# A change to a kernel

A Trainium2 kernel in raw Bass. Each change is traced through the code before it is run; then its result is given, and at the end why.

## The inputs

From the reference program:

~~~python
kernel_name = 'mk_gnn_ffn_d1_gnn_r8_b8a4d5'
~~~

The reference program's inputs, by name, type and shape:

~~~text
x: float32 [1250, 768]
src: int32 [41250]
dst: int32 [41250]
L0_gnn_W1: float32 [768, 768]
L0_gnn_att_src1: float32 [768]
L0_gnn_att_dst1: float32 [768]
L0_gnn_b1: float32 [768]
L0_gnn_W2: float32 [768, 768]
L0_gnn_att_src2: float32 [768]
L0_gnn_att_dst2: float32 [768]
L0_gnn_b2: float32 [768]
L0_ffn_Wqkv: float32 [768, 2304]
L0_ffn_Wproj: float32 [768, 768]
L0_ffn_Wrouter: float32 [768, 8]
L0_ffn_W1: float32 [8, 768, 384]
L0_ffn_W2: float32 [8, 384, 768]
L0_ffn_ln1_g: float32 [768]
L0_ffn_ln1_b: float32 [768]
L0_ffn_ln2_g: float32 [768]
L0_ffn_ln2_b: float32 [768]
~~~

## The kernel

This version passes the check below. Parts that the changes do not touch are left out, as marked.

~~~python
import numpy as np
import concourse.bass as bass
from concourse import mybir
from contextlib import ExitStack
N = 1250
P = 125
T = N // P
D = 768
KD = D // 128
HALF = D // 2
EDGES = 41250
H = 12
HD = D // H
# ... lines 14 to 33 left out
class Order:
    def __init__(self, eng, sem):
        self.eng, self.sem, self.base, self.turn, self.n = eng, sem, 0, 0, 0
    def did(self, ins):
        ins.then_inc(self.sem, 1)
        self.n += 1
    def wait(self):
        self.eng.wait_ge(self.sem, self.turn + (self.base + self.n))
# ... lines 42 to 46 left out
def build(nc, x, src, dst, gw1, gas1, gad1, gb1, gw2, gas2, gad2, gb2,
          wqkv, wproj, wrouter, w1, w2, ln1g, ln1b, ln2g, ln2b, out):
# ... lines 49 to 59 left out
    def put(name, shape, dt, at=None):
        n = int(np.prod(shape[1:])) * size[dt]
        n = (n + 31) // 32 * 32
        if at is None:
            at = top[0]
            top[0] += n
        put.end = at + n
        assert base + put.end <= nc.sbuf_usable_end, (name, put.end)
        return nc.alloc_sbuf_tensor_at(name, shape, dt, offset=base + at)
# ... lines 69 to 85 left out
    whi = put("whi", [128, KD, D], f32r)
    wlo = put("wlo", [128, KD, D], f32r)
# ... lines 88 to 98 left out
    wst = put("wst", [128, 2, D], f32)
# ... lines 100 to 126 left out
    q2 = put("q2", [128, 2, N], f32r, at=put.end)
    kst = put("kst", [128, 2, N], f32r, at=put.end)
    k2 = put("k2", [128, 2, N], f32r, at=put.end)
    raw = put("raw", [128, 2, N], f32, at=put.end)
    wqhi = put("wqhi", [128, 2, KD, 128], f32r, at=put.end)
    wqlo = put("wqlo", [128, 2, KD, 128], f32r, at=put.end)
    wqst = put("wqst", [128, 2, KD, 128], f32, at=put.end)
    prob = put("prob", [P, 3, 2 * GQ], f32, at=put.end)
    prhi = put("prhi", [P, RING, 2 * GQ], f32r, at=put.end)
    prlo = put("prlo", [P, RING, 2 * GQ], f32r, at=put.end)
    vhi = put("vhi", [P, 2, T, 128], f32r, at=put.end)
    vlo = put("vlo", [P, 2, T, HD], f32r, at=put.end)
# ... lines 139 to 145 stand in the diff
    wphi = put("wphi", [128, KD, D], f32r, at=XT)
    wplo = put("wplo", [128, KD, D], f32r, at=put.end)
    oxhi = put("oxhi", [128, 2, D - 18], f32r, at=put.end)
    oxlo = put("oxlo", [128, 2, D - 18], f32r, at=put.end)
    wpst = put("wpst", [128, 2, D], f32, at=put.end)
    assert put.end <= VAT
    yhi = put("yhi", [128, KD, N], f32r, at=VAT)
    acc = put("acc", [P, T, D], f32, at=HEADS)
    XT2 = put.end
    ylo = put("ylo", [128, KD, N], f32r, at=XT2)
# ... lines 156 to 182 left out
    with ctx:
        ps = ctx.enter_context(nc.psum_tensor("ps", [128, 8 * BANK], f32))
        sems = {}
        def sem(name):
            if name not in sems:
                sems[name] = ctx.enter_context(nc.semaphore(name))
            return sems[name]
# ... lines 190 to 200 left out
        def enter(eng, name, phase, others=ENGINES):
            for o in others:
                if o != name:
                    eng.wait_ge(sem(f"left_{o}"), phase)
# ... lines 205 to 208 left out
        def load_split_sp(sp, n, dram, stage):
            for k in range(KD):
                if k >= 2:
                    sp.wait_ge(sem("w_lo"), KD * n + k - 1)
                sp.dma_start(stage[:, k % 2, :], dram[k * 128:(k + 1) * 128, :]).then_inc(sem(f"w_in{k % 2}"), 16)
        def split_act(act, n, stage, hi, chunks=range(KD)):
            for k in chunks:
                act.wait_ge(sem(f"w_in{k % 2}"), 16 * (KD // 2 * n + k // 2 + 1))
                act.activation(hi[:, k, :], stage[:, k % 2, :], ACT.Copy).then_inc(sem("w_hi"), 1)
        def split_pool(pool, n, stage, hi, lo, chunks=range(KD)):
            for k in chunks:
                pool.wait_ge(sem("w_hi"), KD * n + k + 1)
                pool.tensor_tensor(lo[:, k, :], stage[:, k % 2, :], hi[:, k, :].bitcast(f32), ALU.subtract)\
                    .then_inc(sem("w_lo"), 1)
        def gemm_pe(pe, n, source, ready, hi, lo, whi_, wlo_):
            def transposes(t, u):
                if source is None:
# ... lines 226 to 243 left out
            with pe.Fori(0, T // 2 - 1) as i:
# ... lines 245 to 251 left out
        def gemm_hi(act, n, hi, t, u):
            act.wait_ge(sem("tile_raw"), t + (T * n + 3))
            act.wait_ge(sem("tile_y"), t + (T * n + 1))
            act.activation(halves(hi[:, u, :]), two(2 * u, 128, 3 * P), ACT.Copy).then_inc(sem("tile_hi"), 1)
        def gemm_lo(dve, n, hi, lo, t, u):
            dve.wait_ge(sem("tile_hi"), t + (T * n + 1))
            dve.tensor_tensor(halves(lo[:, u, :]), two(2 * u, 128, 3 * P), halves(hi[:, u, :]).bitcast(f32),
                              ALU.subtract).then_inc(sem("tile_lo"), 1)
        def ring_sp(sp, n, dram, ring):
            with sp.Fori(0, T // 2) as i:
# ... lines 262 to 265 left out
        def scores_dve(dve, n, i, u):
# ... lines 267 to 274 left out
            dve.tensor_tensor(halves(hlo[:, ds(t, 1), :].rearrange("p o d -> p (o d)")), y,
                              halves(hhi[:, ds(t, 1), :].rearrange("p o d -> p (o d)")).bitcast(f32), ALU.subtract)\
                .then_inc(sem("tile_yfree"), 1)
        def scores_act(act, n, i, u):
            t = 2 * i + u
            act.wait_ge(sem("tile_y"), t + (T * n + 3))
            act.activation(halves(hhi[:, ds(t, 1), :].rearrange("p o d -> p (o d)")), two(4 + 2 * u, P, HALF), ACT.Copy)\
                .then_inc(sem("tile_yhi"), 1)
        def h_phase_dve(dve, n):
            gemm_lo(dve, n, txhi, txlo, 0, 0)
            with dve.Fori(0, T // 2 - 1) as i:
# ... lines 286 to 292 left out
        def h_phase_act(act, n, row=None):
# ... lines 294 to 297 left out
            with act.Fori(0, T // 2 - 1) as i:
# ... lines 299 to 314 left out
        def agg_pe(pe, n):
# ... lines 316 to 332 left out
                                     ptlo[:, u, s * P:(s + 1) * P], hhi[:, s, h * HALF:(h + 1) * HALF],
                                     hlo[:, s, h * HALF:(h + 1) * HALF], s == 0, s == T - 1)
                last.then_inc(sem("agg_sum"), 1)
            transposes(0, 0)
            with pe.Fori(0, T // 2 - 1) as i:
                transposes(2 * i + 1, 1)
                sums(2 * i, 0)
                transposes(2 * i + 2, 0)
                sums(2 * i + 1, 1)
# ... lines 342 to 356 stand in the diff
                    extra(k, k % 2)
            if extra:
                with pool.Fori(0, (T - 4) // 2) as i:
                    for v in range(2):
                        extra(2 * i + (4 + v), v)
        def agg_steps(eng, step, order=None, per=0):
            for k in range(3):
                step(k, k)
            with eng.Fori(0, (T - 6) // 2) as i:
# ... lines 366 to 373 left out
        def agg_act(act, n, extra=None):
            act.wait_ge(sem("agg_esb_raw"), n + 1)
            act.activation(halves(esb[:, 0:1000]), two(0, P, 500), ACT.Copy).then_inc(sem("agg_esb"), 1)
            act.activation(esb[:, 1000:N], bank(2, P, 250), ACT.Copy).then_inc(sem("agg_esb"), 1)
            act.wait_ge(sem("agg_esb"), 2 * n + 2)
            def sloped(t, u):
                act.wait_ge(sem("agg_raw"), t + (T * n + 1))
                act.activation(lg2[:, u, :], esb[:, :], ACT.Identity, scale=SLOPE, bias=ed02[:, ds(t, 1)])\
                    .then_inc(sem("agg_sl"), 1)
            def exponential(t, u):
                act.wait_ge(sem("agg_l"), t + (T * n + 1))
                act.activation(lg2[:, u, :], lg2[:, u, :], ACT.Exp, bias=zsum[:, u, 0:1]).then_inc(sem("agg_e"), 1)
            def higher(t, u):
                act.wait_ge(sem("agg_raw"), t + (T * n + 3))
                act.wait_ge(sem("agg_sum"), t + (T * n + 1))
                act.activation(halves(pthi[:, u, 0:1000]), two(0, P, 500), ACT.Copy).then_inc(sem("agg_hi"), 1)
                act.activation(pthi[:, u, 1000:N], bank(2, P, 250), ACT.Copy).then_inc(sem("agg_hi"), 1)
            def step(s, k):
                u = k % 2
                if k < T:
                    higher(s, u)
                if k + 1 < T:
                    exponential(s + 1, 1 - u)
                if k + 2 < T:
                    sloped(s + 2, u)
                if extra:
                    extra(s, k)
            sloped(0, 0)
            sloped(1, 1)
            exponential(0, 0)
            agg_steps(act, step)
        def agg_dve(dve, order, n, per, before, finish, after):
            def maximum(t, u):
                dve.wait_ge(sem("agg_cand"), t + (T * n + 1))
                order.did(dve.tensor_reduce(zsum[:, u, 2:3], cand[:, :], AX.X, ALU.max))
                order.wait()
                dve.sem_inc(sem("agg_maxed"), 1)
                order.did(dve.tensor_scalar(zsum[:, u, 3:4], zsum[:, u, 2:3], ed[:, ds(t, 1)], -1.0, ALU.add, ALU.mult))
                order.wait()
                dve.scalar_tensor_tensor(zsum[:, u, 0:1], zsum[:, u, 3:4], SLOPE, zsum[:, u, 3:4], ALU.mult, ALU.min)\
                    .then_inc(sem("agg_m"), 1)
# ... lines 415 to 424 left out
            def lower(t, u):
                dve.wait_ge(sem("agg_hi"), 2 * t + (2 * T * n + 2))
                dve.tensor_tensor(halves(ptlo[:, u, 0:1000]), two(0, P, 500), halves(pthi[:, u, 0:1000]).bitcast(f32), ALU.subtract)
                dve.tensor_tensor(ptlo[:, u, 1000:N], bank(2, P, 250), pthi[:, u, 1000:N].bitcast(f32), ALU.subtract)\
                    .then_inc(sem("agg_lo"), 1)
            def ending(t, u):
                order.did(dve.reciprocal(zsum[:, u, 5:6], wsum[:, ds(t, 1)]))
                dve.wait_ge(sem("agg_sum"), t + (T * n + 3))
                order.wait()
                finish(t, u)
            def step(s, k):
# ... lines 436 to 445 left out
                if k + 3 < T:
                    maximum(s + 3, 1 - u)
                after(s, k)
            maximum(0, 0)
            leaky(0, 0)
            maximum(1, 1)
            leaky(1, 1)
            weigh(0, 0)
            maximum(2, 0)
            dve.wait_ge(sem("agg_w"), T * n + 1)
            agg_steps(dve, step, order, per)
# ... lines 457 to 464 stand in the diff
        def by_pool(j):
            return j % 5 in (0, 4)
        def wait_lo(eng, p, e, j):
            n = UNITS * e + j
            pool = by_pool(j)
            each = sum(by_pool(k) == pool for k in range(PAIR))
            count = sum(by_pool(k) == pool for k in range(n + 1)) - sum(by_pool(k) == pool for k in range(n + 1, 0))
            eng.wait_ge(sem("pr_lo_pool" if pool else "pr_lo"), each * p + (count + 3))
        def attention_pe(pe):
# ... lines 474 to 490 left out
            def rough(p, e, t):
                if t == 0:
                    pe.wait_ge(sem("q_lo"), 2 * p + e + 1)
                    pe.wait_ge(sem("kst_set"), 2 * p + e + 1)
                    pe.wait_ge(sem("raw_set"), 6 * p + 6)
                    if e == 1:
                        pe.wait_ge(sem("m_set"), 4 * p + 2)
                else:
                    pe.wait_ge(sem("max"), 20 * p + 10 * e + t)
                for c, (a, b) in enumerate(((0, 512), (512, 1024), (1024, N))):
                    last = pe.matmul(bank(c, P, b - a), qst[:, e, t * P:(t + 1) * P],
                                     kst[:, e, a:b], start=True, stop=True)
                last.then_inc(sem("rough"), 1)
# ... lines 504 to 509 left out
            def scores(p, e, j):
# ... lines 511 to 513 left out
                for z in range(2):
# ... lines 515 to 518 left out
                    last = pe.matmul(o, k2[:, e, kt * P:(kt + 1) * P], q2[:, e, g * GQ:(g + 1) * GQ],
                                     start=False, stop=True)
                last.then_inc(sem("st"), 1)
            def weighted(p, e, j):
# ... lines 523 to 530 left out
                for z in range(2):
                    kt = 2 * kp + z
                    hi, lo = prhi[:, r, z * GQ:(z + 1) * GQ], prlo[:, r, z * GQ:(z + 1) * GQ]
                    pe.matmul(ps[:, b:b + GQ], vhi[:, e, kt, :], hi, start=kt == 0, stop=False)
                    pe.matmul(ps[0:HD, b:b + GQ], vlo[:, e, kt, :], hi, start=False, stop=False)
                    last = pe.matmul(ps[:, b:b + GQ], vhi[:, e, kt, :], lo, start=False, stop=kt == T - 1)
                last.then_inc(sem("pv"), 1)
            def start(p, e, between=lambda j: None):
                pe.wait_ge(sem("m_set"), 4 * p + (2 * e + 2))
                pe.wait_ge(sem("qk_split"), 2 * p + (e + 1))
                pe.wait_ge(sem("q2_set"), 2 * p + (e + 1))
                for j in range(LAG):
                    scores(p, e, j)
                    between(j)
            def head(p, e, other):
# ... lines 546 to 554 stand in the diff
                    weighted(p, e, j)
            def pair(p, last):
                head(p, 0, (p, 1))
                if not last:
                    project(p + 1, lambda: tail(p, 0), lambda: start(p, 1))
                    head(p, 1, (p + 1, 0))
                    start(p + 1, 0, lambda j: weighted(p, 1, UNITS - LAG + j))
                else:
# ... lines 563 to 569 stand in the diff
            maxima(0, 0)
            start(0, 0)
            with pe.Fori(0, H // 2 - 1) as p:
                pair(p, False)
            pair(H // 2 - 1, True)
        def attention_act(act):
            def split_qk(p):
                act.wait_ge(sem("wq_in"), 32 * p + 32)
                if not isinstance(p, int):
                    act.wait_ge(sem("qk_raw"), 6 * p)
                act.activation(wqhi[:, :, :, :].rearrange("p m k c -> p (m k c)"),
                               wqst[:, :, :, :].rearrange("p m k c -> p (m k c)"), ACT.Copy).then_inc(sem("wq_hi"), 1)
            def set_raw(p, chunks=range(6)):
                if not isinstance(p, int) and chunks[0] == 0:
                    act.wait_ge(sem("qk_split"), 2 * p)
                for j in chunks:
# ... lines 586 to 588 left out
                    act.activation(raw[:, m, at:at + n], bank(c, 128, n), ACT.Copy).then_inc(sem("raw_set"), 1)
            def set_k(p, e):
                r = 64 * e
                act.wait_ge(sem("raw_set"), 6 * p + 6)
                act.wait_ge(sem("q_hi"), 2 * p + e + 1)
                act.activation(kst[64 - r:128 - r, e, :], raw[r:r + 64, 1, :], ACT.Copy).then_inc(sem("kst_set"), 1)
            def set_q(p, e):
                r = 64 * e
                act.activation(q2[r:r + 64, e, :], qst[r:r + 64, e, :].bitcast(f32), ACT.Copy).then_inc(sem("q2_set"), 1)
            def set_m(p, e):
                r = 64 * (1 - e)
                act.wait_ge(sem("m_raw"), 2 * p + e + 1)
                act.activation(halves(q2[r:r + 1, e, 0:1000]), two(0, 1, 500), ACT.Copy).then_inc(sem("m_set"), 1)
                act.activation(q2[r:r + 1, e, 1000:N], bank(2, 1, 250), ACT.Copy).then_inc(sem("m_set"), 1)
            def exps(p, e, between):
                for j in range(UNITS):
                    n = UNITS * e + j
                    act.wait_ge(sem("st"), PAIR * p + (n + 1))
                    act.wait_ge(sem("pv"), PAIR * p + (n + 1 + PV0 - RING))
                    act.activation(prhi[:, n % RING, :], bank(3 + n % 3, P, 2 * GQ), ACT.Exp, scale=float(HD) ** -0.5)
                    wait_lo(act, p, e, j - place(e, j)[1])
                    act.activation(prob[:, n % 3, :], bank(3 + n % 3, P, 2 * GQ), ACT.Exp, scale=float(HD) ** -0.5)\
                        .then_inc(sem("exp"), 1)
# ... lines 612 to 623 stand in the diff
                exps(p, 0, steps)
                if not last:
                    set_raw(p + 1, range(5))
                exps(p, 1, more)
            act.sem_inc(sem("exp"), 3)
            split_qk(0)
            set_raw(0)
            set_k(0, 0)
            set_q(0, 0)
            set_m(0, 0)
            with act.Fori(0, H // 2 - 1) as p:
                pair(p, False)
            pair(H // 2 - 1, True)
        def lower(eng, p, e, j, done):
# ... lines 638 to 641 left out
            eng.tensor_tensor(prlo[:, n % RING, :], prob[:, n % 3, :], prhi[:, n % RING, :].bitcast(f32), ALU.subtract)\
                .then_inc(sem(done), 1)
        def attention_dve(dve, order):
            dve.sem_inc(sem("o_row"), 2)
            dve.sem_inc(sem("pr_lo"), 3)
            dve.wait_ge(sem("heads_clear"), 1)
            def split(p, e, step):
                r = 64 * e
                if step == 0:
                    dve.wait_ge(sem("raw_set"), 6 * p + 6)
                    if not isinstance(p, int) or p > 0:
                        dve.wait_ge(sem("st"), PAIR * p + (UNITS * e - UNITS))
                    dve.tensor_copy(qst[r:r + 64, e, :], raw[r:r + 64, 0, :]).then_inc(sem("q_hi"), 1)
                elif step == 1:
                    dve.tensor_copy(kst[r:r + 64, e, :], raw[r:r + 64, 1, :]).then_inc(sem("k_hi"), 1)
                elif step == 2:
                    dve.wait_ge(sem("q_hi"), 2 * p + e + 1)
                    dve.tensor_tensor(qst[64 - r:128 - r, e, :], raw[r:r + 64, 0, :], qst[r:r + 64, e, :].bitcast(f32),
                                      ALU.subtract).then_inc(sem("q_lo"), 1)
                else:
                    dve.wait_ge(sem("k_hi"), 2 * p + e + 1)
                    dve.tensor_tensor(k2[r:r + 64, e, :], raw[r:r + 64, 1, :], kst[r:r + 64, e, :].bitcast(f32),
                                      ALU.subtract).then_inc(sem("qk_split"), 1)
            def maximum(p, e, t):
                dve.wait_ge(sem("rough"), 20 * p + (10 * e + t + 1))
                dve.tensor_reduce(mcol[:, e, t:t + 1], ps[0:P, 0:N], AX.X, ALU.max, negate=True).then_inc(sem("max"), 1)
            def outputs(p, e, g):
                slot = (NG * e + g) % 2
                dve.wait_ge(sem("pv"), PAIR * p + (UNITS * e + 5 * g + 5 + PV0))
                if e == g == 0:
                    dve.wait_ge(sem("v_set"), 2 * p + 2)
                b = (6 + slot) * BANK
                order.did(dve.reciprocal(rz[:, slot, :], ps[HD:2 * HD, b:b + GQ]))
                order.wait()
                dve.tensor_tensor(outt[64 * e:64 * e + HD, ds(p, 1), g * GQ:(g + 1) * GQ].rearrange("c o q -> c (o q)"),
# ... lines 677 to 691 stand in the diff
            def pair(p, last):
                head(p, 0, (p, 1))
                head(p, 1, None if last else (p + 1, 0))
            for step in range(4):
                split(0, 0, step)
            for t in range(T):
                maximum(0, 0, t)
            with dve.Fori(0, H // 2 - 1) as p:
                order.loop(p, 2 * NG)
                pair(p, False)
            order.end(H // 2 - 1)
            pair(H // 2 - 1, True)
        def experts_pe(pe):
# ... lines 705 to 727 left out
            with pe.Fori(0, NE) as e:
# ... lines 729 to 732 left out
        PH_EDGES, PH_H1, PH_G1, PH_H2, PH_G2, PH_V, PH_ATT, PH_O, PH_T, PH_R = range(1, 11)
        @block.sync
        def _(sp):
# ... lines 736 to 740 left out
                sp.dma_start(eraw[full:full + 1, a, 2, 0:EDGES % 128],
                             e[(256 + full) * 128:EDGES].rearrange("(p k) -> p k", p=1)).then_inc(sem("edges_in"), 16)
            load_split_sp(sp, 0, gw1, wst)
            for g in range(2):
                sp.dma_start(xall[:, 5 * g:5 * g + 5, :], x_t[:, 5 * g:5 * g + 5, :]).then_inc(sem(f"x_in{g}"), 16)
            sp.dma_start(att[:, 0, :], bcast(gas1)).then_inc(sem("att_in"), 16)
            sp.dma_start(att[:, 1, :], bcast(gad1)).then_inc(sem("att_in"), 16)
            sp.dma_start(brow[:, :], bcast(gb1)).then_inc(sem("brow_in"), 16)
            leave(sp, "sync")
            leave(sp, "sync")
# ... lines 751 to 756 stand in the diff
                for u in range(2):
# ... lines 758 to 764 stand in the diff
            leave(sp, "sync")
            ring_sp(sp, 1, hid_d, tin)
            leave(sp, "sync")
            enter(sp, "sync", PH_H2)
            sp.dma_start(lnrow[:, 0, :], bcast(ln1g)).then_inc(sem("lnrow_in"), 16)
            sp.dma_start(lnrow[:, 1, :], bcast(ln1b)).then_inc(sem("lnrow_in"), 16)
            for u in range(2):
                for n in ("x1", "xa", "xn"):
                    sp.sem_inc(sem(f"{n}_out{u}"), 16)
                sp.dma_start(xres[:, u, :], x_t[:, u, :]).then_inc(sem(f"xres_in{u}"), 16)
            def g2_rows(t, u, more):
                if more:
                    sp.wait_ge(sem("xres_free"), t + 1)
                    sp.dma_start(xres[:, u, :], x_t[:, ds(t + 2, 1), :]).then_inc(sem(f"xres_in{u}"), 16)
                for n, dram, buf in (("x1", x1_d, tin), ("xa", xa_d, xab), ("xn", xn_d, xnb)):
                    sp.wait_ge(sem(f"{n}_row"), t + 1)
                    sp.dma_start(dram.rearrange("(t p) d -> p t d", p=P)[:, ds(t, 1), :], buf[:, u, :])\
                        .then_inc(sem(f"{n}_out{u}"), 16)
# ... lines 783 to 788 stand in the diff
                for n in ("x1", "xa", "xn"):
# ... lines 790 to 796 stand in the diff
            def load_qk(p):
                sp.wait_ge(sem("wq_lo"), p + 1)
                for m in range(2):
                    sp.dma_start(wqst[:, m, :, :], wqkv.rearrange("(k r) c -> r k c", r=128)[:, :, ds(m * D + p * 128, 128)])\
                        .then_inc(sem("wq_in"), 16)
            load_qk(0)
            with sp.Fori(0, H // 2 - 1) as p:
                load_qk(p + 1)
            sp.wait_ge(sem("qk_raw"), 6 * (H // 2))
            load_split_sp(sp, 3, wproj, wpst)
# ... lines 807 to 810 left out
            with sp.Fori(0, T // 2) as i:
# ... lines 812 to 833 left out
            with sp.Fori(0, NE - 1) as e:
# ... lines 835 to 841 left out
        def _(pool):
# ... lines 843 to 852 left out
                if start < end:
                    order.did(pool.memset(lohi[:, 0, start:end], float(P * j)))
                start, end = STRIDE * j, (STRIDE * (j + 1) if j < T - 1 else ECOLS)
                order.did(pool.memset(lohi[:, 1, start:end], float(P * (j + 1))))
            order.wait()
            order.did(pool.affine_select(out=ident[:, :], in_=ident[:, :], compare_op=ALU.not_equal, fill=1.0,
                                         base=0, pattern=[[-1, 128]], channel_multiplier=1))
            order.wait()
            pool.sem_inc(sem("consts"), 1)
            split_pool(pool, 0, wst, whi, wlo)
# ... lines 863 to 870 stand in the diff
            def affine(t, u):
                pool.wait_ge(sem("xn_normed"), t + 1)
                pool.tensor_tensor(xnb[:, u, :], xnb[:, u, :], lnrow[:, 0, :], ALU.mult).then_inc(sem("xn_scaled"), 1)
                pool.wait_ge(sem("xn_scaled"), t + 1)
                pool.tensor_tensor(xnb[:, u, :], xnb[:, u, :], lnrow[:, 1, :], ALU.add).then_inc(sem("xn_row"), 1)
            pool.wait_ge(sem("lnrow_in"), 32)
# ... lines 877 to 883 stand in the diff
                    if part == "hi":
                        pool.wait_ge(sem("tile_hi"), t + (2 * T + 1))
                    else:
                        pool.wait_ge(sem("tile_lo"), t + (2 * T + 3))
                    alone(pool)
                    last = pool.tensor_copy(big[:, :, ds(t * P, P)], tile[:, u, :].rearrange("p (k c) -> p k c", k=KD))
                last.then_inc(sem("v_copied"), 1)
            with pool.Fori(0, T // 2) as i:
                whole(2 * i, 0)
# ... lines 893 to 906 stand in the diff
                pool.tensor_tensor(wqlo[:, :, :, :], wqst[:, :, :, :], wqhi[:, :, :, :].bitcast(f32), ALU.subtract)\
                    .then_inc(sem("wq_lo"), 1)
            def set_v(p, e, part):
                values = val[:, ds(p, 1), :, HD * e:HD * (e + 1)].rearrange("p o t c -> p (o t) c")
                if part == 0:
                    pool.wait_ge(sem("pv"), PAIR * p + (UNITS * e - UNITS + PV0))
                    alone(pool)
                    pool.tensor_copy(vhi[:, e, :, 0:HD], values).then_inc(sem("v_hi"), 1)
                else:
                    pool.wait_ge(sem("v_hi"), 2 * p + (e + 1))
                    alone(pool)
                    pool.tensor_tensor(vlo[:, e, :, :], values, vhi[:, e, :, 0:HD].bitcast(f32), ALU.subtract)\
                        .then_inc(sem("v_set"), 1)
            def head(p, e, steps):
                for j in range(UNITS):
                    if by_pool(j):
                        lower(pool, p, e, j, "pr_lo_pool")
                    if j in steps:
# ... lines 925 to 930 stand in the diff
                head(p, 0, {0: lambda: set_v(p, 1, 0), 5: lambda: set_v(p, 1, 1), 10: lambda: split_qk(p + 1)})
                head(p, 1, {0: lambda: set_v(p + 1, 0, 0), 5: lambda: set_v(p + 1, 0, 1)})
            steps, more = {0: lambda: set_v(H // 2 - 1, 1, 0), 5: lambda: set_v(H // 2 - 1, 1, 1)}, {}
            for k in range(KD):
                (steps, more)[k // 3][5 * (k % 3) + 10] = lambda k=k: split_pool(pool, 3, wpst, wphi, wplo, (k,))
            head(H // 2 - 1, 0, steps)
            head(H // 2 - 1, 1, more)
            leave(pool, "gpsimd")
            enter(pool, "gpsimd", PH_ATT)
# ... lines 940 to 953 left out
            with pool.Fori(0, T // 2) as i:
# ... lines 955 to 960 left out
            def split_w(n, e, st, hi, lo):
                pool.wait_ge(sem(f"{n}_hi"), e + 1)
                pool.tensor_tensor(lo[:, :, :], st[:, :, :], hi[:, :, :].bitcast(f32), ALU.subtract)\
# ... lines 964 to 970 left out
            with pool.Fori(0, NE - 1) as e:
# ... lines 972 to 975 left out
        def _(pe):
# ... lines 977 to 992 left out
            def count_edges(steps):
                turns = steps // 8
                with pe.Fori(0, T // 2) as jj:
                    for v in range(2):
                        pe.wait_ge(sem("block_read"), 2 * jj + v + 1)
                        def turn(r, first, last):
                            for u in range(8):
                                pe.wait_ge(sem("oh_ready"), (2 * jj + v) * steps + r * 8 + (u + 1))
# ... lines 1001 to 1006 left out
                        with pe.Fori(1, turns - 1) as r:
                            turn(r, False, False)
                        turn(turns - 1, False, True)
                        pe.wait_ge(sem("oh_free"), (2 * jj + v + 1) * steps + 8)
# ... lines 1011 to 1019 left out
            pe.wait_ge(sem("w_lo"), KD * 1)
            gemm_pe(pe, 0, lambda t, u: tin[:, u, :], ready_x, txhi, txlo, whi, wlo)
# ... lines 1022 to 1026 left out
            pe.wait_ge(sem("w_lo"), KD * 2)
# ... lines 1028 to 1031 left out
            gemm_pe(pe, 1, lambda t, u: tin[:, u, :], slot_ready(0), txhi, txlo, whi, wlo)
# ... lines 1033 to 1036 left out
            enter(pe, "tensor", PH_G2)
            pe.wait_ge(sem("w_lo"), KD * 3)
            gemm_pe(pe, 2, lambda t, u: vtin[:, u, :], slot_ready(1), vxhi, vxlo, wvhi, wvlo)
# ... lines 1040 to 1044 left out
            pe.wait_ge(sem("w_lo"), KD * 4)
# ... lines 1046 to 1071 left out
        def _(act):
            split_act(act, 0, wst, whi)
            for t in range(T):
# ... lines 1075 to 1077 left out
                act.activation(esb[:, 0:D], xall[:, t, :], ACT.Copy, accum_out=lnc[:, t, 0:1]).then_inc(sem("ln_sum"), 1)
            act.wait_ge(sem("ln_sum"), T)
            act.activation(lnc[:, :, 1:2], lnc[:, :, 0:1], ACT.Copy, scale=-1.0 / D).then_inc(sem("ln_mean"), 1)
# ... lines 1081 to 1092 left out
            with act.Fori(0, T // 2) as jj:
                for v in range(2):
                    act.wait_ge(sem("block_done"), 2 * jj + v + 1)
                    got = ps[0:P, 3 * v * BANK:3 * v * BANK + N]
                    act.activation(cnt[:, ds(2 * jj + v, 1), :].rearrange("p o n -> p (o n)"), got, ACT.Copy)
                    act.activation(far[:, ds(2 * jj + v, 1), :].rearrange("p o n -> p (o n)"), got, ACT.Relu,
                                   scale=-FAR, bias=viol[0:P, 2:3]).then_inc(sem("block_read"), 1)
            act.wait_ge(sem("ln_rstd"), 1)
            leave(act, "scalar")
            enter(act, "scalar", PH_EDGES, ("vector",))
            def normed(t, u):
                act.wait_ge(sem("tile_raw"), t + 1)
                act.activation(tin[:, u, :], xall[:, ds(t, 1), :].rearrange("p o d -> p (o d)"), ACT.Copy,
                               scale=lnc[:, ds(t, 1), 5:6].rearrange("p o c -> p (o c)")).then_inc(sem("h1_row"), 1)
# ... lines 1107 to 1114 stand in the diff
            leave(act, "scalar")
            enter(act, "scalar", PH_H2)
            def norms(s, k):
                a, b = 0 <= k - 2 < T, 0 <= k - 3 < T
                u, v = k % 2, (k - 3) % 2
                if a:
                    act.wait_ge(sem("var_a"), s - 1)
                    act.activation(stat[:, u, 1:2], stat[:, u, 1:2], ACT.Sqrt).then_inc(sem("root_a"), 1)
                if b:
                    act.wait_ge(sem("var_b"), s - 2)
                    act.activation(stat[:, v, 5:6], stat[:, v, 5:6], ACT.Sqrt).then_inc(sem("root_b"), 1)
                if a:
                    act.wait_ge(sem("rstd_a"), s - 1)
                    act.wait_ge(sem(f"xa_out{u}"), 8 * s + (16 - 8 * u) - 16)
                    act.activation(xab[:, u, :], tin[:, u, :], ACT.Identity, scale=stat[:, u, 2:3], bias=stat[:, u, 3:4])\
                        .then_inc(sem("xa_row"), 1)
                if b:
                    act.wait_ge(sem("rstd_b"), s - 2)
                    act.wait_ge(sem(f"xn_out{v}"), 8 * s + (16 - 8 * v) - 24)
                    act.activation(xnb[:, v, :], xab[:, v, :], ACT.Identity, scale=stat[:, v, 6:7], bias=stat[:, v, 7:8])\
                        .then_inc(sem("xn_normed"), 1)
# ... lines 1136 to 1142 stand in the diff
            def v_out(t, u):
                act.wait_ge(sem("tile_y"), t + (2 * T + 3))
                act.activation(val[:, :, ds(t, 1), :].rearrange("p (a r) o c -> p a r (o c)", a=2),
                               two(4 + 2 * u, P, HALF).rearrange("p a (r c) -> p a r c", c=128), ACT.Copy)\
                    .then_inc(sem("tile_yfree"), 1)
            v_hi(0, 0)
            with act.Fori(0, T // 2 - 1) as i:
                v_hi(2 * i + 1, 1)
                v_out(2 * i, 0)
                v_hi(2 * i + 2, 0)
# ... lines 1153 to 1168 left out
            def o_hi(t, u):
                act.wait_ge(sem("tile_y"), t + (3 * T + 1))
                act.activation(oxhi[:, u, :].rearrange("p (k c) -> p k c", k=KD), outt[:, :, ds(t * P, P)], ACT.Copy)\
                    .then_inc(sem("tile_hi"), 1)
            o_hi(0, 0)
            with act.Fori(0, T // 2 - 1) as i:
# ... lines 1175 to 1183 left out
            with act.Fori(0, T // 2) as i:
                for u in range(2):
                    t = 2 * i + u
                    act.wait_ge(sem("t2_raw"), t + 3)
                    act.activation(yhi[:, :, ds(t * P, P)].rearrange("p (a k) c -> p a k c", a=2),
                                   two(2 * u, 128, 3 * P).rearrange("p a (k c) -> p a k c", c=P), ACT.Copy)\
                        .then_inc(sem("t2_hi"), 1)
            def split_w(n, e, st, hi):
                act.wait_ge(sem(f"{n}_in"), 16 * e + 16)
                act.activation(hi[:, :, :].rearrange("p k c -> p (k c)"), st[:, :, :].rearrange("p k c -> p (k c)"), ACT.Copy)\
# ... lines 1194 to 1198 left out
            act.activation(wrhi[:, :, :], wrst[:, :, :], ACT.Copy).then_inc(sem("wr_hi"), 1)
            for c, (at, n) in enumerate(CHUNKS):
                act.wait_ge(sem("logt_raw"), c + 1)
                act.activation(logt[:, at:at + n], bank(c, NE, n), ACT.Copy).then_inc(sem("logt"), 1)
# ... lines 1203 to 1218 left out
            with act.Fori(0, NE - 1) as e:
# ... lines 1220 to 1222 left out
        def _(dve):
# ... lines 1224 to 1237 left out
            order.wait()
# ... lines 1239 to 1241 left out
            order.wait()
            order.did(dve.tensor_tensor(lohi[:, 0, :], lohi[:, 0, :], lohi[:, 1, :], ALU.add))
            order.wait()
# ... lines 1245 to 1250 left out
            def one_hots(steps, stride):
                turns = steps // 8
                with dve.Fori(0, T) as j:
                    def turn(r, first):
                        for u in range(8):
                            dve.wait_ge(sem("oh_free"), j * steps + r * 8 + (u + 5))
# ... lines 1257 to 1265 left out
                    with dve.Fori(1, turns) as r:
# ... lines 1267 to 1281 left out
            def finish1(t, u):
# ... lines 1283 to 1285 left out
                order.wait()
# ... lines 1287 to 1299 left out
            def moments(row, u, c, v):
                for h in range(2):
                    order.did(dve.bn_stats(bn[:, u, 6 * h:6 * h + 6], row[:, h * HALF:(h + 1) * HALF]))
                order.wait()
                alone(dve)
                order.did(dve.bn_aggr(stat[:, u, c:c + 2], bn[:, u, :]))
                order.wait()
                dve.tensor_scalar(stat[:, u, c + 1:c + 2], stat[:, u, c + 1:c + 2], EPS, None, ALU.add).then_inc(sem(f"var_{v}"), 1)
            def inverse(t, u, c, v):
                dve.wait_ge(sem(f"root_{v}"), t + 1)
                order.did(dve.reciprocal(stat[:, u, c + 2:c + 3], stat[:, u, c + 1:c + 2]))
                order.wait()
                dve.scalar_tensor_tensor(stat[:, u, c + 3:c + 4], stat[:, u, c:c + 1], -1.0, stat[:, u, c + 2:c + 3],
                                         ALU.mult, ALU.mult).then_inc(sem(f"rstd_{v}"), 1)
            def finish2(t, u):
# ... lines 1315 to 1317 left out
                order.wait()
# ... lines 1319 to 1321 left out
                order.wait()
                dve.sem_inc(sem("xres_free"), 1)
                dve.sem_inc(sem("x1_row"), 1)
                moments(tin[:, u, :], u, 0, "a")
            def before2(s, k):
                if 0 <= k - 3 < T:
                    dve.wait_ge(sem("xa_row"), s - 3 + 1)
                    moments(xab[:, (k - 3) % 2, :], (k - 3) % 2, 4, "b")
            def after2(s, k):
                if 0 <= k - 2 < T:
                    inverse(s - 2, k % 2, 0, "a")
                if 0 <= k - 3 < T:
# ... lines 1334 to 1340 stand in the diff
            leave(dve, "vector")
            enter(dve, "vector", PH_V)
            attention_dve(dve, order)
            leave(dve, "vector")
            enter(dve, "vector", PH_ATT)
            dve.sem_inc(sem("xar_free"), 2)
            def residual(t, u):
                row = acc[:, ds(t, 1), :].rearrange("p o d -> p (o d)")
                dve.wait_ge(sem("tile_y"), t + (3 * T + 3))
                dve.wait_ge(sem(f"xar_in{u}"), 8 * t + (16 - 8 * u))
                order.did(dve.tensor_tensor(halves(row), two(4 + 2 * u, P, HALF), halves(xain[:, u, :]), ALU.add))
                order.wait()
# ... lines 1353 to 1356 left out
            def o_lo(t, u):
                dve.wait_ge(sem("tile_hi"), t + (3 * T + 1))
                dve.tensor_tensor(oxlo[:, u, :].rearrange("p (k c) -> p k c", k=KD), outt[:, :, ds(t * P, P)],
                                  oxhi[:, u, :].rearrange("p (k c) -> p k c", k=KD).bitcast(f32), ALU.subtract)\
                    .then_inc(sem("tile_lo"), 1)
            o_lo(0, 0)
            with dve.Fori(0, T // 2 - 1) as i:
# ... lines 1364 to 1375 left out
            with dve.Fori(0, T // 2) as i:
                for u in range(2):
                    t = 2 * i + u
                    dve.wait_ge(sem("t2_hi"), t + 1)
                    dve.tensor_tensor(ylo[:, :, ds(t * P, P)].rearrange("p (a k) c -> p a k c", a=2),
                                      two(2 * u, 128, 3 * P).rearrange("p a (k c) -> p a k c", c=P),
                                      yhi[:, :, ds(t * P, P)].rearrange("p (a k) c -> p a k c", a=2).bitcast(f32),
                                      ALU.subtract).then_inc(sem("t2_lo"), 1)
# ... lines 1384 to 1386 left out
            dve.tensor_tensor(wrlo[:, :, :], wrst[:, :, :], wrhi[:, :, :].bitcast(f32), ALU.subtract).then_inc(sem("wr_split"), 1)
            dve.wait_ge(sem("logit_raw"), 1)
            order.did(dve.tensor_copy(logit[:, :, :].rearrange("p t e -> p (t e)"), ps[0:P, 3 * BANK:3 * BANK + T * NE]))
            order.wait()
            for t in range(T):
                order.did(dve.max(top8[:, t, :], logit[:, t, :]))
            order.wait()
            for t in range(T):
                order.did(dve.max_index(ix8[:, t, :], top8[:, t, :], logit[:, t, :]))
            order.wait()
            order.did(dve.tensor_copy(ixf[:, :, :], ix8[:, :, 0:2]))
            order.did(dve.tensor_tensor(gcol[:, :, 0:1], top8[:, :, 1:2], top8[:, :, 0:1], ALU.subtract))
            order.wait()
# ... lines 1400 to 1402 left out
            order.wait()
            order.did(dve.reciprocal(gcol[:, :, 2:3], gcol[:, :, 0:1]))
            order.wait()
# ... lines 1406 to 1410 left out
            order.wait()
# ... lines 1412 to 1414 left out
            order.wait()
            order.did(dve.tensor_tensor(gate[:, :, :], hot[:, 0, :, :], hot[:, 1, :, :], ALU.add))
            order.wait()
# ... lines 1418 to 1421 left out
            def expert(e, last):
                for j in range(KF * len(CHUNKS)):
# ... lines 1424 to 1428 left out
                    dve.tensor_tensor(htlo[:, f, at:at + n], gel[:, j % 3, 0:n], hthi[:, f, at:at + n].bitcast(f32), ALU.subtract)\
# ... lines 1430 to 1439 left out
            with dve.Fori(0, NE - 1) as e:
# ... lines 1441 to 1458 left out
~~~

## The check

Each version is built for the chip and then run in the instruction-level simulator with its race detector on. The run must end, and the outputs must be finite and agree with the reference within bounds. A version can fail by a data race, a semaphore race, a deadlock, NaN or inf, wrong values, a read of memory that it has not written, or a refusal by the build. The simulator fills memory that was never written with NaN and refuses most reads of bytes that still belong to an earlier tile.

## Change 1, to the kernel above

~~~diff
--- before.py
+++ after.py
@@ -139,7 +139,7 @@
     rz = put("rz", [HD, 2, GQ], f32, at=put.end)
     wvhi = put("wvhi", [128, KD, D], f32r, at=HEADS)
     wvlo = put("wvlo", [128, KD, D], f32r, at=put.end)
-    wvst = put("wvst", [128, 2, D], f32, at=put.end)
+    wvst = put("wvst", [128, KD, D], f32, at=put.end)
     vtin = put("vtin", [P, 2, D], f32, at=put.end)
     vxhi = put("vxhi", [128, 2, D - 18], f32r, at=put.end)
     vxlo = put("vxlo", [128, 2, D - 18], f32r, at=put.end)
@@ -342,15 +342,22 @@
             transposes(T - 1, 1)
             sums(T - 2, 0)
             sums(T - 1, 1)
-        def agg_pool(pool, n, extra=None):
+        def agg_pool(pool, n, extra=None, early=None):
             pool.wait_ge(sem("agg_esb"), 2 * n + 2)
             def candidates(t):
                 pool.wait_ge(sem("agg_maxed"), t + (T * n + 1))
                 alone(pool)
                 pool.tensor_tensor(cand[:, :], esb[:, :], far[:, ds(t, 1), :].rearrange("p o n -> p (o n)"),
                                    ALU.subtract).then_inc(sem("agg_cand"), 1)
-            with pool.Fori(0, T - 4) as t:
-                candidates(t)
+            if early:
+                for k in range(3):
+                    candidates(k)
+                for k in range(3):
+                    early(k)
+                    candidates(3 + k)
+            else:
+                with pool.Fori(0, T - 4) as t:
+                    candidates(t)
             for k in range(4):
                 candidates(T - 4 + k)
                 if extra:
@@ -457,8 +464,10 @@
             dve.wait_ge(sem("agg_w"), T * (n + 1))
         PV0 = UNITS + RING
         PAIR = 2 * UNITS
-        ROUGH_AT = (6, 8, 10, 12, 13, 15, 17, 18, 20, 21)
-        MAXIMA_AT, SET_M_AT, SPLIT_AT, SET_K_AT, SET_Q_AT, SPLIT_QK_AT = 22, 23, 2, 3, 7, 9
+        ROUGH_AT = ((5, 7, 9, 11, 13, 15, 17, 19, 21, 23), (6, 8, 10, 12, 13, 15, 17, 18, 20, 21))
+        MAXIMA_AT = (24, 22)
+        SET_M_AT = (24, 23)
+        SPLIT_AT, SET_K_AT, SET_Q_AT, SPLIT_QK_AT = (1, 2), 3, 7, 9
         def place(e, j):
             n = UNITS * e + j
             return n % 3, 2 if n < 2 else 3
@@ -546,9 +555,9 @@
                 for j in range(LAG, UNITS):
                     scores(p, e, j)
                     weighted(p, e, j - LAG)
-                    if other is not None and j in ROUGH_AT:
-                        rough(*other, ROUGH_AT.index(j))
-                    if other is not None and j == MAXIMA_AT:
+                    if other is not None and j in ROUGH_AT[e]:
+                        rough(*other, ROUGH_AT[e].index(j))
+                    if other is not None and j == MAXIMA_AT[e]:
                         maxima(*other)
             def tail(p, e):
                 for j in range(UNITS - LAG, UNITS):
@@ -563,7 +572,6 @@
                     start(p, 1, lambda j: weighted(p, 0, UNITS - LAG + j))
                     head(p, 1, None)
                     tail(p, 1)
-            pe.wait_ge(sem("heads_clear"), 1)
             project(0)
             for t in range(T):
                 rough(0, 0, t)
@@ -612,12 +620,12 @@
                     if j in between:
                         between[j]()
             def pair(p, last):
-                steps = {SET_K_AT: lambda: set_k(p, 1), SET_Q_AT: lambda: set_q(p, 1), SET_M_AT: lambda: set_m(p, 1)}
+                steps = {SET_K_AT: lambda: set_k(p, 1), SET_Q_AT: lambda: set_q(p, 1), SET_M_AT[0]: lambda: set_m(p, 1)}
                 more = {}
                 if not last:
                     steps[SPLIT_QK_AT] = lambda: split_qk(p + 1)
                     more = {LAG - 1: lambda: set_raw(p + 1, (5,)), SET_K_AT: lambda: set_k(p + 1, 0),
-                            SET_Q_AT: lambda: set_q(p + 1, 0), SET_M_AT: lambda: set_m(p + 1, 0)}
+                            SET_Q_AT: lambda: set_q(p + 1, 0), SET_M_AT[1]: lambda: set_m(p + 1, 0)}
                 else:
                     for k in range(KD):
                         (steps, more)[k // 3][5 * (k % 3) + 9] = lambda k=k: split_act(act, 3, wpst, wphi, (k,))
@@ -677,15 +685,15 @@
                                   ps[0:HD, b:b + GQ], rz[:, slot, :], ALU.mult).then_inc(sem("o_row"), 1)
             def head(p, e, other):
                 for j in range(UNITS):
-                    if other is not None and j in ROUGH_AT:
-                        maximum(*other, ROUGH_AT.index(j))
+                    if other is not None and j in ROUGH_AT[e]:
+                        maximum(*other, ROUGH_AT[e].index(j))
                     if not by_pool(j):
                         lower(dve, p, e, j, "pr_lo")
                     done = j - LAG - 2
                     if done >= 0 and done % 5 == 4:
                         outputs(p, e, done // 5)
-                    if other is not None and 0 <= j - SPLIT_AT < 4:
-                        split(*other, j - SPLIT_AT)
+                    if other is not None and 0 <= j - SPLIT_AT[e] < 4:
+                        split(*other, j - SPLIT_AT[e])
                 for done in range(UNITS - LAG - 2, UNITS):
                     if done % 5 == 4:
                         outputs(p, e, done // 5)
@@ -751,6 +759,7 @@
             enter(sp, "sync", PH_H1, ("tensor", "vector", "scalar"))
             sp.dma_start(att[:, 0, :], bcast(gas2)).then_inc(sem("att_in"), 16)
             sp.dma_start(att[:, 1, :], bcast(gad2)).then_inc(sem("att_in"), 16)
+            load_split_sp(sp, 1, gw2, wst)
             sp.sem_inc(sem("g1_out0"), 16)
             sp.sem_inc(sem("g1_out1"), 16)
             with sp.Fori(0, T // 2) as i:
@@ -758,7 +767,6 @@
                     sp.wait_ge(sem("g1_row"), 2 * i + u + 1)
                     sp.dma_start(hid_d.rearrange("(t p) d -> p t d", p=P)[:, ds(2 * i + u, 1), :], tin[:, u, :])\
                         .then_inc(sem(f"g1_out{u}"), 16)
-            load_split_sp(sp, 1, gw2, wst)
             for u in range(2):
                 sp.wait_ge(sem(f"g1_out{u}"), 16 * (T // 2 + 1))
             sp.dma_start(brow[:, :], bcast(gb2)).then_inc(sem("brow_in"), 16)
@@ -783,6 +791,9 @@
             with sp.Fori(0, T // 2 - 1) as i:
                 for u in range(2):
                     g2_rows(2 * i + u, u, True)
+            sp.wait_ge(sem("left_tensor"), PH_G2)
+            for k in range(KD):
+                sp.dma_start(wvst[:, k, :], wqkv[k * 128:(k + 1) * 128, 2 * D:3 * D]).then_inc(sem(f"w_in{k % 2}"), 16)
             for u in range(2):
                 g2_rows(T - 2 + u, u, False)
             for u in range(2):
@@ -790,7 +801,6 @@
                     sp.wait_ge(sem(f"{n}_out{u}"), 16 * (T // 2 + 1))
             leave(sp, "sync")
             enter(sp, "sync", PH_G2)
-            load_split_sp(sp, 2, wqkv[:, 2 * D:3 * D], wvst)
             ring_sp(sp, 2, xn_d, vtin)
             leave(sp, "sync")
             enter(sp, "sync", PH_V)
@@ -863,8 +873,7 @@
             leave(pool, "gpsimd")
             leave(pool, "gpsimd")
             enter(pool, "gpsimd", PH_H1, ("tensor", "vector", "scalar"))
-            agg_pool(pool, 0, None)
-            split_pool(pool, 1, wst, whi, wlo)
+            agg_pool(pool, 0, early=lambda k: split_pool(pool, 1, wst, whi, wlo, (2 * k, 2 * k + 1)))
             leave(pool, "gpsimd")
             leave(pool, "gpsimd")
             enter(pool, "gpsimd", PH_H2)
@@ -877,7 +886,6 @@
             agg_pool(pool, 1, affine)
             leave(pool, "gpsimd")
             enter(pool, "gpsimd", PH_G2)
-            split_pool(pool, 2, wvst, wvhi, wvlo)
             pool.sem_inc(sem("v_copied"), 2)
             def whole(t, u):
                 for part, tile, big in (("hi", vxhi, xthi), ("lo", vxlo, xtlo)):
@@ -893,14 +901,6 @@
                 whole(2 * i + 1, 1)
             leave(pool, "gpsimd")
             enter(pool, "gpsimd", PH_V)
-            order.did(pool.memset(q2[:, :, :].bitcast(f32), 0.0))
-            order.did(pool.memset(k2[:, :, :].bitcast(f32), 0.0))
-            order.did(pool.memset(vhi[:, :, :, HD:].bitcast(f32), 1.0))
-            order.wait()
-            order.did(pool.memset(k2[64:65, 0, :].bitcast(f32), 1.0))
-            order.did(pool.memset(k2[0:1, 1, :].bitcast(f32), 1.0))
-            order.wait()
-            pool.sem_inc(sem("heads_clear"), 1)
             pool.sem_inc(sem("wq_lo"), 1)
             def split_qk(p):
                 pool.wait_ge(sem("wq_hi"), p + 1)
@@ -925,6 +925,14 @@
                         steps[j]()
             pool.sem_inc(sem("pr_lo_pool"), 3)
             split_qk(0)
+            order.did(pool.memset(q2[:, :, :].bitcast(f32), 0.0))
+            order.did(pool.memset(k2[:, :, :].bitcast(f32), 0.0))
+            order.did(pool.memset(vhi[:, :, :, HD:].bitcast(f32), 1.0))
+            order.wait()
+            order.did(pool.memset(k2[64:65, 0, :].bitcast(f32), 1.0))
+            order.did(pool.memset(k2[0:1, 1, :].bitcast(f32), 1.0))
+            order.wait()
+            pool.sem_inc(sem("heads_clear"), 1)
             set_v(0, 0, 0)
             set_v(0, 0, 1)
             with pool.Fori(0, H // 2 - 1) as p:
@@ -1107,8 +1115,7 @@
             h_phase_act(act, 0, normed)
             leave(act, "scalar")
             enter(act, "scalar", PH_H1, ("tensor", "vector"))
-            agg_act(act, 0, None)
-            split_act(act, 1, wst, whi)
+            agg_act(act, 0, lambda s, k: split_act(act, 1, wst, whi, (2 * k, 2 * k + 1)) if k < 3 else None)
             leave(act, "scalar")
             enter(act, "scalar", PH_G1)
             h_phase_act(act, 1)
@@ -1136,7 +1143,9 @@
             agg_act(act, 1, norms)
             leave(act, "scalar")
             enter(act, "scalar", PH_G2)
-            split_act(act, 2, wvst, wvhi)
+            for k in range(KD):
+                act.wait_ge(sem(f"w_in{k % 2}"), 16 * (KD + k // 2 + 1))
+                act.activation(wvhi[:, k, :], wvst[:, k, :], ACT.Copy).then_inc(sem("w_hi"), 1)
             def v_hi(t, u):
                 act.wait_ge(sem("v_copied"), t + 1)
                 gemm_hi(act, 2, vxhi, t, u)
@@ -1334,7 +1343,10 @@
                     inverse(s - 3, (k - 3) % 2, 4, "b")
             agg_dve(dve, order, 1, 4 + 1 + 2 * 4, before2, finish2, after2)
             leave(dve, "vector")
-            enter(dve, "vector", PH_G2)
+            enter(dve, "vector", PH_G2, ("tensor", "scalar"))
+            for k in range(KD):
+                dve.wait_ge(sem("w_hi"), KD * 2 + k + 1)
+                dve.tensor_tensor(wvlo[:, k, :], wvst[:, k, :], wvhi[:, k, :].bitcast(f32), ALU.subtract).then_inc(sem("w_lo"), 1)
             with dve.Fori(0, T // 2) as i:
                 gemm_lo(dve, 2, vxhi, vxlo, 2 * i, 0)
                 gemm_lo(dve, 2, vxhi, vxlo, 2 * i + 1, 1)
~~~

### Trace

1. Hunks in order.
 - `wvst`: [128,2,D] to [128,KD,D]; `vtin`, `vxhi`, `vxlo` move up.
 - `agg_pool` gains `early`: `cand`, `agg_maxed`, `agg_cand`.
 - `ROUGH_AT`, `MAXIMA_AT`, `SET_M_AT`, `SPLIT_AT` become per-head; their uses in PE, ACT and DVE follow.
 - The PE wait on `heads_clear` is removed.
 - `load_split_sp(sp, 1, gw2, wst)` moves before the `g1_out` seeds and the row loop.
 - Six `wvst` loads on `w_in0`/`w_in1` move ahead of the last `g2_rows`; the n=2 `load_split_sp` goes.
 - Pool: split 1 goes inside `agg_pool`; split 2 goes; head memsets follow `split_qk(0)`.
 - ACT: split 1 as an `extra`; split 2 is an explicit loop.
 - DVE: `enter` at PH_G2 names only tensor and scalar; a new loop writes `wvlo` and raises `w_lo`.

2. Space. `wvst` grows from 6144 to 18432 bytes, so the V block from `HEADS` is 3·18432 + 6144 + 2·6016 = 73472 bytes. The attention buffers share that base: `q2`, `kst`, `k2`, `raw` at 10016 each, three `wq` tensors at 6144 each, `vhi` 10240, `vlo` 5120, `prob`, `prhi`, `prlo` and more (the first one is left out). With 2·GQ in a bank and five units per g, GQ is 250. `q2` through `prob` alone is 64512, `vhi` and `vlo` take it to 79872. The V block stays inside that extent, so no space fault shows. What lives at `HEADS` during the second aggregation is left out.

3. Does split 1 inside the aggregation deadlock? Pool runs candidates 0,1,2, then `early(0)`, which waits `w_hi` ≥ 6+0+1 = 7. ACT raises it after its step 0: `higher(0)` needs `agg_raw` ≥ 3, `exponential(1)` needs `agg_l` ≥ 2, `sloped(2)` needs `agg_raw` ≥ 3. The DVE prologue supplies these with `leaky(1, 1)` and `weigh(0, 0)`, which need candidates 0 and 1 only. `maximum(2, 0)` needs candidate 2, already issued. Then `candidates(3)`, `early(1)`, and so on: ACT step k needs `leaky(k+1)`, and Pool has issued candidate k+2 by then. No cycle shows here.

4. Does the SP order stall? For k=2 SP waits `w_lo` ≥ 6+1 = 7, for k=5 ≥ 10, so the `g1_out` seeds come only after `early(1)`. That needs ACT step 1, whose `exponential(2)` needs `leaky(2)`, while the prologue stops at leaky 1 and weigh 0. The DVE step lines 436 to 445 are left out; by the prologue's spacing leaky 2 and weigh 1 are in step 0. The first `finish1` needs `agg_sum` ≥ 3, and PE issues `transposes(1, 1)` before `sums(0, 0)`, so weigh 1 must precede it. No printed line closes a cycle.

5. Is `wst` overwritten too soon? SP enters PH_H1 with tensor, vector and scalar. PE waited `w_lo` ≥ 6 before gemm 0, so Pool's reads of `wst` precede `left_tensor`. The same edge frees `whi` and `wlo`. Within split 1, `w_in0` receives chunk 2 only after `w_lo` ≥ 7, which is after ACT's wait for chunk 0. One load per semaphore is in flight there.

6. The new `wvst` loads. SP does `sp.wait_ge(sem("left_tensor"), PH_G2)` and then issues six DMAs with `.then_inc(sem(f"w_in{k % 2}"), 16)` and no wait between them. Chunks 0,2,4 add to `w_in0`, chunks 1,3,5 to `w_in1`. After two splits each semaphore holds 16·6 = 96. ACT then does `act.wait_ge(sem(f"w_in{k % 2}"), 16 * (KD + k // 2 + 1))`: 112 for k=0, 128 for k=2, 144 for k=4.
 Can 112 on `w_in0` be reached without chunk 0 being whole? All three DMAs can be outstanding. The Trainium skill's DMA page says each DMA's sixteen increments come from engines that finish independently, that completion is not FIFO per issuing engine, and that two DMAs in flight on one semaphore let the later one's early increments fill the earlier one's count. For example, 15 from chunk 0 plus 1 from chunk 2 make 112. ACT then reads `wvst[:, 0, :]` while one engine's share is still to land.

7. Does another line order them? The old `load_split_sp` held chunk 2 behind `sp.wait_ge(sem("w_lo"), KD * n + k - 1)`, reached only after ACT had passed its wait for chunk 0 and the lower part was done. That wait is gone for n=2. ACT's `enter` at PH_G2 could help if `left_sync` meant all six loads had landed, but SP's last waits before `leave(sp, "sync")` are for `x1_out`, `xa_out` and `xn_out`. The body of `leave` is left out; no printed wait by SP names `w_in`. So thresholds 112 and 128 can be met by different increments. Only 144 is a full total.
 For comparison, `wq_in` is waited at the total of its two loads, 32p+32, and `x_in{g}`, `xres_in{u}` keep one semaphore per load or slot. The n=2 wait is of another kind.

8. Does SP's early wait deadlock? PE leaves after `sums(T - 1, 1)`. The loop before covers rows 0 to 7 and loads `xres` rows up to 9, so DVE is not waiting on anything behind the wait. It closes.

9. DVE's shorter `enter`: it writes `wvlo` after `w_hi` ≥ 13, which ACT raises only after its full `enter` including gpsimd and sync. That closes transitively. `w_lo` reaches 18 from DVE before PE's `KD * 3`.

10. `heads_clear`: `project(0)` needs `wqhi`/`wqlo`, which Pool now finishes before the memsets. Pool seeds `wq_lo`, SP loads, ACT raises `wq_hi`, Pool splits: no cycle. DVE still waits `heads_clear`; ACT's `set_k` waits `q_hi`, PE's `start` waits `qk_split`, both raised after it. `q2`, `k2` and `vhi` are covered.

11. Attention slots. For e=0 DVE splits at j=1..4, ACT's `set_k` is at 3, PE's first `rough` at 5. The last `rough` and DVE maximum are at 23, maxima and `set_m` at 24, the last of 25 units. At j=1 the split waits `st` ≥ PAIR·p, all earlier scores. PE and DVE index the same e. It closes.

12. Weighing. The certain departure is in steps 6 and 7: three DMAs in flight share `w_in0` and three share `w_in1`, with intermediate waits. A detector of waits that different increments can meet should report it on any schedule. Less certain is a data race of the early `wvst` load against buffers still in use at `HEADS`, whose layout is left out. The forecast is a semaphore race at the V weight loads; the remaining hope for a pass is a simulator that orders DMAs of one queue.

Verdict before the run: it fails with a semaphore race (chance of passing: 24 in 100).

### Result

The version failed with a semaphore race.

~~~text
SemaphoreRace: Activation (I-6353) waits for semaphore $102 w_in0 >= 112, which can be met by SP (I-312) (incremented it to 112) and also by SP (I-316) (incremented it to 144): on hardware the wait may pass after either.
~~~

## Trying a fix

Step 6 found this: `w_in0 >= 112` is ACT's wait for chunk 0, and SP's I-312 and I-316 (likely chunks 0 and 4) both feed it. `w_in1` has the same slip. A repair must wait for each semaphore's total, 144, which keeps the early unthrottled loads.

~~~diff
--- before.py
+++ after.py
@@ -1145,5 +1145,5 @@
             enter(act, "scalar", PH_G2)
             for k in range(KD):
-                act.wait_ge(sem(f"w_in{k % 2}"), 16 * (KD + k // 2 + 1))
+                act.wait_ge(sem(f"w_in{k % 2}"), 16 * (KD + KD // 2))
                 act.activation(wvhi[:, k, :], wvst[:, k, :], ACT.Copy).then_inc(sem("w_hi"), 1)
             def v_hi(t, u):
~~~

Earlier splits leave 96 on each semaphore, and three loads add 48, so 144 needs every increment of all three. DVE reads `wvst` behind ACT's `w_hi`, so it is covered too. The loads of split 3 belong to a later phase and cannot fill this count. No new wait cycle arises, since all six loads are issued without waits between them. The remaining risk is a data race at `HEADS`, whose earlier tenants are left out, or a hidden attention-slot fault. Chance of passing: 80 in 100.

The patched version passed the check.

The run confirms the cure in the simulator; the patched version was not run on a chip. The early loads stay. At 144 on `w_in0`, ACT's first copy also waits for chunks 2 and 4, and at 144 on `w_in1` its second copy also waits for chunks 3 and 5, so no copy can overlap a later load on its own semaphore. "A repair must wait for each semaphore's total" is too strong: a semaphore per chunk would also do. That the messages' instructions are chunks 0 and 4 stayed a guess.

## Why change 1 failed

The rule is in the Trainium skill's DMA page: an intermediate count on a semaphore that several DMAs in flight share does not show which of them has landed; only the full total does. Before the change, `sp.wait_ge(sem("w_lo"), KD * n + k - 1)` in `load_split_sp` kept one load per semaphore in flight. By that page a chip could be harmed too: ACT could read stale parts of `wvst`. Not run on a chip.

The trace in hindsight. The forecast was right. Steps 6 and 7 decided it and hold: the thresholds that are no total, and the removed `w_lo` wait as the lost protection.

Step 2 took GQ as 250 and left the layout at `HEADS` open; step 4 guessed the DVE step from the prologue; step 7 left `leave` unseen; step 11 took 25 units from that GQ.

The doubt in step 12, early `wvst` loads over buffers at `HEADS`, applies equally to the patched version, which keeps those loads and passes the simulator. That run also closes the deadlock questions of steps 3, 4, 8 and 10 there. The hope that the checker orders these DMAs of one queue for this wait is refuted by the message.

To carry over. When a staged load loop is changed to issue every DMA at once on a shared semaphore, check that each consumer waits for the full total of the loads in flight, because the removed buffer-reuse wait may have been what made the intermediate counts sound.
